# A change to a kernel

A Trainium2 kernel in raw Bass. Each change is traced through the code before it is run; then its result is given, and at the end why.

## The inputs

From the reference program:

~~~python
kernel_name = 'mk_dlrm_tower_d1_rec_r8_1a3c7e'
~~~

The reference program's inputs, by name, type and shape:

~~~text
dense_ctx: float32 [1024, 16]
ids: int32 [1024, 32]
tbl_0: float32 [12500, 64]
tbl_1: float32 [1000, 64]
tbl_2: float32 [1250, 64]
tbl_3: float32 [12500, 64]
tbl_4: float32 [1250, 64]
tbl_5: float32 [1250, 64]
tbl_6: float32 [125000, 64]
tbl_7: float32 [1250, 64]
tbl_8: float32 [1250, 64]
tbl_9: float32 [1250, 64]
tbl_10: float32 [1250, 64]
tbl_11: float32 [1250, 64]
tbl_12: float32 [1250, 64]
tbl_13: float32 [125000, 64]
tbl_14: float32 [12500, 64]
tbl_15: float32 [1250, 64]
tbl_16: float32 [125000, 64]
tbl_17: float32 [1250, 64]
tbl_18: float32 [1250, 64]
tbl_19: float32 [1000, 64]
tbl_20: float32 [12500, 64]
tbl_21: float32 [12500, 64]
tbl_22: float32 [12500, 64]
tbl_23: float32 [1000, 64]
tbl_24: float32 [1250, 64]
tbl_25: float32 [1250, 64]
tbl_26: float32 [12500, 64]
tbl_27: float32 [1000, 64]
tbl_28: float32 [1000, 64]
tbl_29: float32 [1000, 64]
tbl_30: float32 [1250, 64]
tbl_31: float32 [1250, 64]
W_top1: float32 [512, 512]
b_top1: float32 [512]
W_top2: float32 [512, 256]
b_top2: float32 [256]
W_top3: float32 [256, 1]
L0_rec_kernel: float32 [64, 496, 64]
~~~

## The kernel

This version passes the check below.

~~~python
import concourse.bass as bass
from concourse import mybir
from contextlib import ExitStack
BATCH, FIELDS, EMBED, DENSE = 1024, 32, 64, 16
H1, H2 = 512, 256
P = 128
PAIRS = FIELDS * (FIELDS - 1) // 2
HALVES = 2
HB = BATCH // HALVES
BT = HB // P
PACKS = FIELDS // 2
TILE_SUMS = P // 2
ZT = H1 // P
RAW = 8
XRING = 20
TRING = 3
PRING = 10
BURST = 4
KLOADS = ((1, 3), (4, 5), (6, 7), (8, 9), (10, 11), (12, 13), (14, 15))
UNITS = [(k, m) for k in range(1, PACKS) for m in range(k + k % 2)]
NU = len(UNITS)
UNIT_COLS = [EMBED if k == m else P for k, m in UNITS]
UNIT_COL = [sum(UNIT_COLS[:u]) for u in range(NU)]
KCOLS = sum(UNIT_COLS)
SUMS = [(u, n) for u, (k, m) in enumerate(UNITS) for n in range(1 if k == m else 2)]
NS = len(SUMS)
def z_slot(s):
    return s // TILE_SUMS, s % 4, s % TILE_SUMS // 4
BURSTS = [list(range(v, v + BURST)) for v in range(0, HALVES * NU, BURST)]
NB = len(BURSTS)
def packs_due(b):
    if b >= NB:
        return []
    top = [v // NU * PACKS + UNITS[v % NU][0] for v in (BURSTS[b][0] - 1, BURSTS[b][-1]) if v >= 0]
    return list(range(top[0] + 1 if len(top) > 1 else 0, top[-1] + 1))
def phases():
    out, at, flat = [], 0, [(h, s) for h in range(HALVES) for s in range(NS)]
    for b in range(NB + 2):
        ready = min(b, NB) * BURST
        phase = []
        while at < len(flat) and flat[at][0] * NU + SUMS[flat[at][1]][0] < ready:
            phase.append(flat[at])
            at += 1
            if flat[at - 1][1] % TILE_SUMS == TILE_SUMS - 1 or flat[at - 1][1] == NS - 1:
                break
        out.append(phase)
    return out
PHASES = phases()
while not PHASES[-1]:
    PHASES.pop()
PHASES_TO = {(h, s): sum(bool(q) for q in PHASES[:b + 1]) for b, phase in enumerate(PHASES) for h, s in phase}
UNIT_SUMMED = [PHASES_TO[v // NU, max(s for s, (u, _) in enumerate(SUMS) if u == v % NU)] for v in range(HALVES * NU)]
LAST_SUM = [min(NS, (t + 1) * TILE_SUMS) - 1 for t in range(ZT)]
PIECES = 4
MLP_AFTER = {NB // 2 + 2 + piece: piece for piece in range(PIECES)}
PIECE_BANKS = (2, 2, 2, 1)
PER_HALF = sum(PIECE_BANKS)
def piece_count(h, piece):
    return h * PER_HALF + sum(PIECE_BANKS[:piece + 1])
def turns():
    out = []
    for b, burst in enumerate(BURSTS):
        out += [("unit", v) for v in burst]
        if b in MLP_AFTER:
            out.append(("piece", (0, MLP_AFTER[b])))
    return out + [("piece", (1, piece)) for piece in range(PIECES)]
TURNS = turns()
TURN_OF = {who: a for a, who in enumerate(TURNS)}
def build(nc, ids, tables, kmat, dense, w1, b1, w2, b2, w3, sel, sel_dense, ident, y):
    fp32, i32 = mybir.dt.float32, mybir.dt.int32
    ALU, ACT = mybir.AluOpType, mybir.ActivationFunctionType
    ctx = ExitStack()
    with ctx:
        def sb(name, shape, dt=fp32):
            return ctx.enter_context(nc.sbuf_tensor(name, shape, dt))
        def sem(name):
            return ctx.enter_context(nc.semaphore(name))
        ids_sb = sb("ids_sb", [P, BATCH // P, FIELDS], i32)
        ident_sb = sb("ident_sb", [P, P])
        sel_sb = sb("sel_sb", [P, 62])
        sel_dense_sb = sb("sel_dense_sb", [P, 4, 32])
        w1_sb = sb("w1_sb", [P, ZT, H1])
        w2_sb = sb("w2_sb", [P, H1 // P, H2])
        w3_sb = sb("w3_sb", [P, H2 // P])
        b1_sb = sb("b1_sb", [P, H1 // P])
        b2_sb = sb("b2_sb", [P, H2 // P])
        dense_sb = sb("dense_sb", [P, BATCH])
        k_sb = sb("k_sb", [P, KCOLS])
        raw = sb("raw", [P, RAW, BT, 2, EMBED])
        xt = sb("xt", [P, XRING, HB])
        prod = sb("prod", [P, PRING, 2, HB])
        zt = sb("zt", [P, ZT, HB])
        h1 = sb("h1", [P, H1 // P, HB])
        h2 = sb("h2", [P, H2 // P, HB])
        y_sb = sb("y_sb", [1, BATCH])
        t_ps = ctx.enter_context(nc.psum_tensor("t_ps", [P, TRING, 2, HB], fp32))
        prep_ps = ctx.enter_context(nc.psum_tensor("prep_ps", [P, HB], fp32))
        z_ps = ctx.enter_context(nc.psum_tensor("z_ps", [P, HB], fp32))
        ids_in, ident_in, sel_in, weights_in = sem("ids_in"), sem("ident_in"), sem("sel_in"), sem("weights_in")
        k_in = [sem(f"k_in{n}") for n in range(len(KLOADS))]
        gathered = [sem(f"gathered{s}") for s in range(RAW)]
        transposed, x_copied = sem("transposed"), sem("x_copied")
        t_done, prod_done, summed, z_copied = sem("t_done"), sem("prod_done"), sem("summed"), sem("z_copied")
        layer_done, layer_copied, y_stored = sem("layer_done"), sem("layer_copied"), sem("y_stored")
        block = ctx.enter_context(nc.Block())
        def half_unit(v):
            h, u = divmod(v, NU)
            k, m = UNITS[u]
            return h, u, k, m
        @block.sync
        def _(sp):
            sp.dma_start(ids_sb[:], ids).then_inc(ids_in, 16)
            sp.dma_start(ident_sb[:], ident).then_inc(ident_in, 16)
            for n, (first, last) in enumerate(KLOADS):
                us = [u for u, (k, _) in enumerate(UNITS) if first <= k <= last]
                begin, end = UNIT_COL[us[0]], UNIT_COL[us[-1]] + UNIT_COLS[us[-1]]
                sp.dma_start(k_sb[:, begin:end], kmat[:, begin:end]).then_inc(k_in[n], 16)
        @block.gpsimd
        def _(pool):
            pool.wait_ge(ids_in, 16)
            for p in range(HALVES * PACKS):
                h, k = divmod(p, PACKS)
                if p >= RAW:
                    pool.wait_ge(transposed, p - RAW + 1)
                for f in range(2):
                    for t in range(BT):
                        nc.gpsimd.indirect_dma_start(
                            raw[:, p % RAW, t, f, :], None, tables[2 * k + f],
                            bass.IndirectOffsetOnAxis(ap=ids_sb[:, h * BT + t, 2 * k + f:2 * k + f + 1], axis=0),
                        ).then_inc(gathered[p % RAW], 16)
        @block.scalar
        def _(act):
            act.dma_start(sel_sb[:], sel).then_inc(sel_in, 16)
            act.dma_start(sel_dense_sb[:], sel_dense).then_inc(sel_in, 16)
            act.dma_start(dense_sb[:], dense).then_inc(sel_in, 16)
            for dst, src in ((w1_sb, w1), (w2_sb, w2), (w3_sb, w3), (b1_sb, b1), (b2_sb, b2)):
                act.dma_start(dst[:], src).then_inc(weights_in, 16)
            def copy_x(p):
                act.wait_ge(transposed, p + 1)
                if p >= XRING:
                    act.wait_ge(prod_done, NU)
                nc.scalar.activation(xt[:, p % XRING, :], prep_ps[:], ACT.Copy).then_inc(x_copied, 1)
            def copy_z(h, t):
                act.wait_ge(summed, PHASES_TO[h, LAST_SUM[t]])
                if h:
                    act.wait_ge(layer_done, piece_count(0, 1))
                nc.scalar.activation(zt[:, t, :], z_ps[:], ACT.Copy).then_inc(z_copied, 1)
            def copy_layer(h, piece):
                slot = TURN_OF["piece", (h, piece)] % TRING
                if h == 0 and piece == 0:
                    act.wait_ge(weights_in, 80)
                for n in range(PIECE_BANKS[piece]):
                    act.wait_ge(layer_done, piece_count(h, piece) - PIECE_BANKS[piece] + n + 1)
                    if piece < 2:
                        m = 2 * piece + n
                        nc.scalar.activation(h1[:, m, :], t_ps[:, slot, n, :], ACT.Relu,
                                             bias=b1_sb[:, m:m + 1]).then_inc(layer_copied, 1)
                    elif piece == 2:
                        nc.scalar.activation(h2[:, n, :], t_ps[:, slot, n, :], ACT.Relu,
                                             bias=b2_sb[:, n:n + 1]).then_inc(layer_copied, 1)
                    else:
                        nc.scalar.activation(y_sb[:, h * HB:(h + 1) * HB], t_ps[0:1, slot, 0, :],
                                             ACT.Copy).then_inc(layer_copied, 1)
                if piece == PIECES - 1:
                    act.wait_ge(layer_copied, piece_count(h, piece))
                    act.dma_start(y[:, h * HB:(h + 1) * HB], y_sb[:, h * HB:(h + 1) * HB]).then_inc(y_stored, 16)
            for p in packs_due(0):
                copy_x(p)
            for b in range(len(PHASES)):
                if b in MLP_AFTER:
                    copy_layer(0, MLP_AFTER[b])
                for p in packs_due(b + 1):
                    copy_x(p)
                for h, s in PHASES[b]:
                    if s in LAST_SUM:
                        copy_z(h, LAST_SUM.index(s))
            for piece in range(PIECES):
                copy_layer(1, piece)
            act.wait_ge(y_stored, 16 * HALVES)
        @block.vector
        def _(dve):
            def multiply(v):
                h, u, k, m = half_unit(v)
                slot, own = TURN_OF["unit", v] % TRING, v % PRING
                here = (h * PACKS + k) % XRING
                dve.wait_ge(x_copied, h * PACKS + k + 1)
                if v >= PRING:
                    dve.wait_ge(summed, UNIT_SUMMED[v - PRING])
                dve.wait_ge(t_done, v + 1)
                if m < k:
                    nc.vector.tensor_tensor(prod[:, own], t_ps[:, slot],
                                            xt[:, here:here + 1, :].broadcast_to([P, 2, HB]),
                                            ALU.mult).then_inc(prod_done, 1)
                else:
                    before = (h * PACKS + k - 1) % XRING
                    nc.vector.tensor_tensor(prod[EMBED:P, own, 0, :], t_ps[EMBED:P, slot, 0, :],
                                            xt[EMBED:P, before, :], ALU.mult)
                    nc.vector.tensor_tensor(prod[0:EMBED, own, 0, :], t_ps[0:EMBED, slot, 1, :],
                                            xt[0:EMBED, here, :], ALU.mult).then_inc(prod_done, 1)
            for v in range(HALVES * NU):
                multiply(v)
        @block.tensor
        def _(pe):
            def take_turn(a):
                if a >= TRING:
                    kind, who = TURNS[a - TRING]
                    if kind == "unit":
                        pe.wait_ge(prod_done, who + 1)
                    else:
                        pe.wait_ge(layer_copied, piece_count(*who))
                return a % TRING
            def transform(v):
                h, u, k, m = half_unit(v)
                slot = take_turn(TURN_OF["unit", v])
                pe.wait_ge(x_copied, h * PACKS + (k if m == k else m) + 1)
                if h == 0 and any(u == UNITS.index((first, 0)) for first, _ in KLOADS):
                    pe.wait_ge(k_in[[first for first, _ in KLOADS].index(k)], 16)
                cols = slice(UNIT_COL[u], UNIT_COL[u] + UNIT_COLS[u])
                if m < k:
                    x = (h * PACKS + m) % XRING
                    nc.tensor.matmul(t_ps[:, slot, 0, :], k_sb[0:EMBED, cols], xt[0:EMBED, x, :], start=True, stop=True)
                    nc.tensor.matmul(t_ps[:, slot, 1, :], k_sb[EMBED:P, cols], xt[EMBED:P, x, :],
                                     start=True, stop=True).then_inc(t_done, 1)
                else:
                    xa, xb = ((h * PACKS + kk) % XRING for kk in (k - 1, k))
                    nc.tensor.matmul(t_ps[EMBED:P, slot, 0, :], k_sb[0:EMBED, cols], xt[0:EMBED, xa, :],
                                     start=True, stop=True)
                    nc.tensor.matmul(t_ps[0:EMBED, slot, 1, :], k_sb[EMBED:P, cols], xt[EMBED:P, xb, :],
                                     start=True, stop=True).then_inc(t_done, 1)
            def transpose_pack(p):
                pe.wait_ge(gathered[p % RAW], 128 * (p // RAW + 1))
                if p:
                    pe.wait_ge(x_copied, p)
                for t in range(BT):
                    last = nc.tensor.transpose(prep_ps[:, t * P:(t + 1) * P], raw[:, p % RAW, t, :, :], ident_sb[:])
                last.then_inc(transposed, 1)
            def feature_sums(phase):
                h, s = phase[-1]
                pe.wait_ge(prod_done, h * NU + SUMS[s][0] + 1)
                for h, s in phase:
                    u, n = SUMS[s]
                    tile, group, pos = z_slot(s)
                    if s % TILE_SUMS == 0 and h * ZT + tile:
                        pe.wait_ge(z_copied, h * ZT + tile)
                    last_tile = tile == ZT - 1
                    last = nc.tensor.matmul(z_ps[32 * group:32 * group + 32, :], sel_sb[:, 30 - 2 * pos:62 - 2 * pos],
                                            prod[:, (h * NU + u) % PRING, n, :], start=(pos == 0),
                                            stop=(pos == 15 and not last_tile))
                if s == NS - 1:
                    for group in range(4):
                        last = nc.tensor.matmul(z_ps[32 * group:32 * group + 32, :], sel_dense_sb[:, group, :],
                                                dense_sb[:, h * HB:(h + 1) * HB], start=False, stop=True)
                last.then_inc(summed, 1)
            def layer(h, piece):
                slot = take_turn(TURN_OF["piece", (h, piece)])
                if piece == 0:
                    pe.wait_ge(z_copied, (h + 1) * ZT)
                    if h == 0:
                        pe.wait_ge(weights_in, 80)
                if piece < 2:
                    for n in range(2):
                        m = 2 * piece + n
                        for t in range(ZT):
                            last = nc.tensor.matmul(t_ps[:, slot, n, :], w1_sb[:, t, m * P:(m + 1) * P], zt[:, t, :],
                                                    start=(t == 0), stop=(t == ZT - 1))
                        last.then_inc(layer_done, 1)
                elif piece == 2:
                    for n in range(2):
                        for t in range(H1 // P):
                            if n == 0:
                                pe.wait_ge(layer_copied, h * PER_HALF + t + 1)
                            last = nc.tensor.matmul(t_ps[:, slot, n, :], w2_sb[:, t, n * P:(n + 1) * P], h1[:, t, :],
                                                    start=(t == 0), stop=(t == H1 // P - 1))
                        last.then_inc(layer_done, 1)
                else:
                    for t in range(H2 // P):
                        pe.wait_ge(layer_copied, h * PER_HALF + H1 // P + t + 1)
                        last = nc.tensor.matmul(t_ps[0:1, slot, 0, :], w3_sb[:, t:t + 1], h2[:, t, :],
                                                start=(t == 0), stop=(t == H2 // P - 1))
                    last.then_inc(layer_done, 1)
            pe.wait_ge(ident_in, 16)
            for p in packs_due(0):
                transpose_pack(p)
            pe.wait_ge(sel_in, 48)
            for b in range(len(PHASES)):
                if b < NB:
                    for v in BURSTS[b]:
                        transform(v)
                if b in MLP_AFTER:
                    layer(0, MLP_AFTER[b])
                for p in packs_due(b + 1):
                    transpose_pack(p)
                if PHASES[b]:
                    feature_sums(PHASES[b])
            for piece in range(PIECES):
                layer(1, piece)
def kernel(dense_ctx, ids, W_top1, b_top1, W_top2, b_top2, W_top3, L0_rec_kernel, **tables):
    import numpy as np
    import concourse.bacc as bacc
    from concourse.bass_utils import run_bass_kernel_spmd
    def pair(i, j):
        return i * (2 * FIELDS - 1 - i) // 2 + (j - i - 1)
    k_epf = np.ascontiguousarray(np.asarray(L0_rec_kernel).transpose(2, 1, 0))
    w1 = np.asarray(W_top1)
    kmat = np.zeros((P, KCOLS), k_epf.dtype)
    w1_rows = np.zeros((ZT, P, H1), w1.dtype)
    sel = np.zeros((P, 62), np.float32)
    sel[:EMBED, 30] = 1
    sel[EMBED:, 31] = 1
    sel_dense = np.zeros((P, 4, 32), np.float32)
    for u, (k, m) in enumerate(UNITS):
        col = UNIT_COL[u]
        if m < k:
            for a in range(2):
                for c in range(2):
                    kmat[a * EMBED:(a + 1) * EMBED, col + c * EMBED:col + (c + 1) * EMBED] = \
                        k_epf[:, pair(2 * m + a, 2 * k + c)]
        else:
            kmat[:EMBED, col:col + EMBED] = k_epf[:, pair(2 * k - 2, 2 * k - 1)]
            kmat[EMBED:, col:col + EMBED] = k_epf[:, pair(2 * k, 2 * k + 1)].T
    for s, (u, n) in enumerate(SUMS):
        k, m = UNITS[u]
        tile, group, pos = z_slot(s)
        row = 32 * group + 2 * pos
        for c in range(2):
            p = pair(2 * m + n, 2 * k + c) if m < k else (pair(2 * k, 2 * k + 1), pair(2 * k - 2, 2 * k - 1))[c]
            w1_rows[tile, row + c] = w1[p]
    for d in range(DENSE):
        group, r = divmod(d, 4)
        sel_dense[d, group, 28 + r] = 1
        w1_rows[ZT - 1, 32 * group + 28 + r] = w1[PAIRS + d]
    dense = np.zeros((P, BATCH), np.asarray(dense_ctx).dtype)
    dense[:DENSE] = np.asarray(dense_ctx).T
    def tiles(a):
        a = np.asarray(a)
        return np.ascontiguousarray(a.reshape(-1, P, a.shape[1]).transpose(1, 0, 2))
    arrays = {
        "ids": np.ascontiguousarray(np.asarray(ids).reshape(BATCH // P, P, FIELDS).transpose(1, 0, 2)),
        "kmat": kmat,
        "dense": dense,
        "w1": np.ascontiguousarray(w1_rows.transpose(1, 0, 2)),
        "b1": np.ascontiguousarray(np.asarray(b_top1).reshape(-1, P).T),
        "w2": tiles(W_top2),
        "b2": np.ascontiguousarray(np.asarray(b_top2).reshape(-1, P).T),
        "w3": np.ascontiguousarray(np.asarray(W_top3).reshape(-1, P).T),
        "sel": sel,
        "sel_dense": sel_dense,
        "ident": np.eye(P, dtype=np.float32),
    }
    for f in range(FIELDS):
        arrays[f"tbl_{f}"] = np.ascontiguousarray(tables[f"tbl_{f}"])
    nc = bacc.Bacc("TRN2", target_bir_lowering=False, num_devices=1)
    aps = {n: nc.dram_tensor(n, a.shape, mybir.dt.from_np(a.dtype), kind="ExternalInput").ap()
           for n, a in arrays.items()}
    y = nc.dram_tensor("y", (1, BATCH), mybir.dt.float32, kind="ExternalOutput").ap()
    build(nc, tables=[aps.pop(f"tbl_{f}") for f in range(FIELDS)], y=y, **aps)
    r = run_bass_kernel_spmd(nc, [arrays], core_ids=[0])
    return r.results[0]["y"].reshape(BATCH, 1)
~~~

## The check

Each version is built for the chip and then run in the instruction-level simulator with its race detector on. The run must end, and the outputs must be finite and agree with the reference within bounds. A version can fail by a data race, a semaphore race, a deadlock, NaN or inf, wrong values, a read of memory that it has not written, or a refusal by the build. The simulator fills memory that was never written with NaN and refuses most reads of bytes that still belong to an earlier tile. The race detector takes semaphore waits and drains, with what follows from them, as order. Queue order serves between TensorE's matmuls and transposes, except in the row-tile case below; on another engine it does not order a compute instruction's write after an earlier compute instruction's read, whatever the distance. It also counts as data races, when nothing orders them, two engines on one PSUM bank and 32-partition quadrant, reads included; two matmuls from different row tiles of one tiling mode into one bank and quadrant; and two Pool instructions in which different Q7 cores both read or both write the same 16 partitions, the cores being counted from each operand's start partition. A wait on an engine's compute instruction covers its earlier compute instructions. Most reads of SBUF or PSUM bytes last written under another tensor's name are refused, padding included.

## Change 1, to the kernel above

~~~diff
--- before.py
+++ after.py
@@ -5,65 +5,65 @@
 H1, H2 = 512, 256
 P = 128
 PAIRS = FIELDS * (FIELDS - 1) // 2
-HALVES = 2
-HB = BATCH // HALVES
-BT = HB // P
+QUARTERS = 4
+QB = BATCH // QUARTERS
+BT = QB // P
 PACKS = FIELDS // 2
-TILE_SUMS = P // 2
-ZT = H1 // P
-RAW = 8
-XRING = 20
+W = 2 * QB
+ZT = 2
+RAW = 16
+XRING = 2 * PACKS
 TRING = 3
-PRING = 10
+PRING = 8
 BURST = 4
-KLOADS = ((1, 3), (4, 5), (6, 7), (8, 9), (10, 11), (12, 13), (14, 15))
-UNITS = [(k, m) for k in range(1, PACKS) for m in range(k + k % 2)]
+UNITS = [(k, tuple(range(m, min(m + 2, k)))) for k in range(1, PACKS) for m in range(0, k, 2)]
 NU = len(UNITS)
-UNIT_COLS = [EMBED if k == m else P for k, m in UNITS]
-UNIT_COL = [sum(UNIT_COLS[:u]) for u in range(NU)]
-KCOLS = sum(UNIT_COLS)
-SUMS = [(u, n) for u, (k, m) in enumerate(UNITS) for n in range(1 if k == m else 2)]
-NS = len(SUMS)
-def z_slot(s):
-    return s // TILE_SUMS, s % 4, s % TILE_SUMS // 4
-BURSTS = [list(range(v, v + BURST)) for v in range(0, HALVES * NU, BURST)]
-NB = len(BURSTS)
+NB = NU // BURST
+TILE_BURSTS = NB // ZT
+PACK_COL = [P * (k * (k - 1) // 2) + EMBED * (k // 2) for k in range(PACKS + 1)]
+KCOLS = PACK_COL[PACKS]
+def weight_cols(k, m):
+    begin = PACK_COL[k] + P * m
+    return slice(begin, begin + (EMBED if m == k else P))
+def burst_sums(b):
+    sums = [(u, n) for u in range(b * BURST, (b + 1) * BURST) for n in range(2)]
+    return sorted(sums, key=lambda un: un[1] == 1 and len(UNITS[un[0]][1]) == 1)
+Z_SLOT = {un: (b // TILE_BURSTS, at % 4, 2 * (b % TILE_BURSTS) + at // 4)
+          for b in range(NB) for at, un in enumerate(burst_sums(b))}
+FREE = [Z_SLOT[u, 1] for u, (_, ms) in enumerate(UNITS) if len(ms) == 1]
+FREE_GROUPS = sorted({(t, g) for t, g, _ in FREE})
 def packs_due(b):
-    if b >= NB:
+    q, at = divmod(b, NB)
+    if q >= QUARTERS:
         return []
-    top = [v // NU * PACKS + UNITS[v % NU][0] for v in (BURSTS[b][0] - 1, BURSTS[b][-1]) if v >= 0]
-    return list(range(top[0] + 1 if len(top) > 1 else 0, top[-1] + 1))
-def phases():
-    out, at, flat = [], 0, [(h, s) for h in range(HALVES) for s in range(NS)]
-    for b in range(NB + 2):
-        ready = min(b, NB) * BURST
-        phase = []
-        while at < len(flat) and flat[at][0] * NU + SUMS[flat[at][1]][0] < ready:
-            phase.append(flat[at])
-            at += 1
-            if flat[at - 1][1] % TILE_SUMS == TILE_SUMS - 1 or flat[at - 1][1] == NS - 1:
-                break
-        out.append(phase)
-    return out
-PHASES = phases()
-while not PHASES[-1]:
-    PHASES.pop()
-PHASES_TO = {(h, s): sum(bool(q) for q in PHASES[:b + 1]) for b, phase in enumerate(PHASES) for h, s in phase}
-UNIT_SUMMED = [PHASES_TO[v // NU, max(s for s, (u, _) in enumerate(SUMS) if u == v % NU)] for v in range(HALVES * NU)]
-LAST_SUM = [min(NS, (t + 1) * TILE_SUMS) - 1 for t in range(ZT)]
+    last = UNITS[at * BURST + BURST - 1][0]
+    due = [k for k in range(PACKS) if k <= last and (at == 0 or k > UNITS[at * BURST - 1][0])]
+    if at == 0 and q:
+        due = due[2:]
+    due = [q * PACKS + k for k in due]
+    if at == NB - 1 and q < QUARTERS - 1:
+        due += [(q + 1) * PACKS, (q + 1) * PACKS + 1]
+    return due
+def before_sums(b):
+    return packs_due(b)[:1] if b > NB else []
+def after_sums(b):
+    return packs_due(b)[len(before_sums(b)):]
 PIECES = 4
-MLP_AFTER = {NB // 2 + 2 + piece: piece for piece in range(PIECES)}
+PIECE_BURST = 2
 PIECE_BANKS = (2, 2, 2, 1)
-PER_HALF = sum(PIECE_BANKS)
-def piece_count(h, piece):
-    return h * PER_HALF + sum(PIECE_BANKS[:piece + 1])
+PER_QUARTER = sum(PIECE_BANKS)
+def piece_after(b):
+    q, at = divmod(b, NB)
+    return (q - 1, at - PIECE_BURST) if q and 0 <= at - PIECE_BURST < PIECES else None
+def piece_count(q, piece):
+    return q * PER_QUARTER + sum(PIECE_BANKS[:piece + 1])
 def turns():
     out = []
-    for b, burst in enumerate(BURSTS):
-        out += [("unit", v) for v in burst]
-        if b in MLP_AFTER:
-            out.append(("piece", (0, MLP_AFTER[b])))
-    return out + [("piece", (1, piece)) for piece in range(PIECES)]
+    for b in range(QUARTERS * NB):
+        out += [("unit", b * BURST + n) for n in range(BURST)]
+        if piece_after(b):
+            out.append(("piece", piece_after(b)))
+    return out + [("piece", (QUARTERS - 1, piece)) for piece in range(PIECES)]
 TURNS = turns()
 TURN_OF = {who: a for a, who in enumerate(TURNS)}
 def build(nc, ids, tables, kmat, dense, w1, b1, w2, b2, w3, sel, sel_dense, ident, y):
@@ -78,8 +78,8 @@
         ids_sb = sb("ids_sb", [P, BATCH // P, FIELDS], i32)
         ident_sb = sb("ident_sb", [P, P])
         sel_sb = sb("sel_sb", [P, 62])
-        sel_dense_sb = sb("sel_dense_sb", [P, 4, 32])
-        w1_sb = sb("w1_sb", [P, ZT, H1])
+        sel_dense_sb = sb("sel_dense_sb", [P, len(FREE_GROUPS), 32])
+        w1_sb = sb("w1_sb", [P, 2 * ZT, H1])
         w2_sb = sb("w2_sb", [P, H1 // P, H2])
         w3_sb = sb("w3_sb", [P, H2 // P])
         b1_sb = sb("b1_sb", [P, H1 // P])
@@ -87,117 +87,121 @@
         dense_sb = sb("dense_sb", [P, BATCH])
         k_sb = sb("k_sb", [P, KCOLS])
         raw = sb("raw", [P, RAW, BT, 2, EMBED])
-        xt = sb("xt", [P, XRING, HB])
-        prod = sb("prod", [P, PRING, 2, HB])
-        zt = sb("zt", [P, ZT, HB])
-        h1 = sb("h1", [P, H1 // P, HB])
-        h2 = sb("h2", [P, H2 // P, HB])
+        xt = sb("xt", [P, XRING, QB])
+        prod = sb("prod", [P, PRING, 4, QB])
+        zt = sb("zt", [P, ZT, W])
+        h1 = sb("h1", [P, H1 // P, QB])
+        h2 = sb("h2", [P, H2 // P, QB])
         y_sb = sb("y_sb", [1, BATCH])
-        t_ps = ctx.enter_context(nc.psum_tensor("t_ps", [P, TRING, 2, HB], fp32))
-        prep_ps = ctx.enter_context(nc.psum_tensor("prep_ps", [P, HB], fp32))
-        z_ps = ctx.enter_context(nc.psum_tensor("z_ps", [P, HB], fp32))
+        t_ps = ctx.enter_context(nc.psum_tensor("t_ps", [P, TRING, 4, QB], fp32))
+        prep_ps = ctx.enter_context(nc.psum_tensor("prep_ps", [P, QB], fp32))
+        z_ps = ctx.enter_context(nc.psum_tensor("z_ps", [P, W], fp32))
         ids_in, ident_in, sel_in, weights_in = sem("ids_in"), sem("ident_in"), sem("sel_in"), sem("weights_in")
-        k_in = [sem(f"k_in{n}") for n in range(len(KLOADS))]
+        k_in = [sem(f"k_in{k}") for k in range(PACKS)]
         gathered = [sem(f"gathered{s}") for s in range(RAW)]
         transposed, x_copied = sem("transposed"), sem("x_copied")
         t_done, prod_done, summed, z_copied = sem("t_done"), sem("prod_done"), sem("summed"), sem("z_copied")
         layer_done, layer_copied, y_stored = sem("layer_done"), sem("layer_copied"), sem("y_stored")
         block = ctx.enter_context(nc.Block())
-        def half_unit(v):
-            h, u = divmod(v, NU)
-            k, m = UNITS[u]
-            return h, u, k, m
         @block.sync
         def _(sp):
             sp.dma_start(ids_sb[:], ids).then_inc(ids_in, 16)
-            sp.dma_start(ident_sb[:], ident).then_inc(ident_in, 16)
-            for n, (first, last) in enumerate(KLOADS):
-                us = [u for u, (k, _) in enumerate(UNITS) if first <= k <= last]
-                begin, end = UNIT_COL[us[0]], UNIT_COL[us[-1]] + UNIT_COLS[us[-1]]
-                sp.dma_start(k_sb[:, begin:end], kmat[:, begin:end]).then_inc(k_in[n], 16)
+            sp.dma_start(sel_sb[:], sel).then_inc(sel_in, 16)
+            sp.dma_start(sel_dense_sb[:], sel_dense).then_inc(sel_in, 16)
+            for k in range(1, PACKS):
+                if k >= 4:
+                    sp.wait_ge(transposed, k - 3)
+                cols = slice(PACK_COL[k], PACK_COL[k + 1])
+                sp.dma_start(k_sb[:, cols], kmat[:, cols]).then_inc(k_in[k], 16)
         @block.gpsimd
         def _(pool):
             pool.wait_ge(ids_in, 16)
-            for p in range(HALVES * PACKS):
-                h, k = divmod(p, PACKS)
+            for p in range(QUARTERS * PACKS):
+                q, k = divmod(p, PACKS)
                 if p >= RAW:
                     pool.wait_ge(transposed, p - RAW + 1)
                 for f in range(2):
                     for t in range(BT):
                         nc.gpsimd.indirect_dma_start(
                             raw[:, p % RAW, t, f, :], None, tables[2 * k + f],
-                            bass.IndirectOffsetOnAxis(ap=ids_sb[:, h * BT + t, 2 * k + f:2 * k + f + 1], axis=0),
+                            bass.IndirectOffsetOnAxis(ap=ids_sb[:, q * BT + t, 2 * k + f:2 * k + f + 1], axis=0),
                         ).then_inc(gathered[p % RAW], 16)
         @block.scalar
         def _(act):
-            act.dma_start(sel_sb[:], sel).then_inc(sel_in, 16)
-            act.dma_start(sel_dense_sb[:], sel_dense).then_inc(sel_in, 16)
+            act.dma_start(ident_sb[:], ident).then_inc(ident_in, 16)
             act.dma_start(dense_sb[:], dense).then_inc(sel_in, 16)
-            for dst, src in ((w1_sb, w1), (w2_sb, w2), (w3_sb, w3), (b1_sb, b1), (b2_sb, b2)):
-                act.dma_start(dst[:], src).then_inc(weights_in, 16)
+            def load_weights():
+                for dst, src in ((w1_sb, w1), (w2_sb, w2), (w3_sb, w3), (b1_sb, b1), (b2_sb, b2)):
+                    act.dma_start(dst[:], src).then_inc(weights_in, 16)
             def copy_x(p):
                 act.wait_ge(transposed, p + 1)
                 if p >= XRING:
-                    act.wait_ge(prod_done, NU)
+                    act.wait_ge(prod_done, (p // PACKS - 1) * NU)
                 nc.scalar.activation(xt[:, p % XRING, :], prep_ps[:], ACT.Copy).then_inc(x_copied, 1)
-            def copy_z(h, t):
-                act.wait_ge(summed, PHASES_TO[h, LAST_SUM[t]])
-                if h:
-                    act.wait_ge(layer_done, piece_count(0, 1))
+            def copy_z(q, t):
+                act.wait_ge(summed, q * NB + (t + 1) * TILE_BURSTS)
+                if q:
+                    act.wait_ge(layer_done, piece_count(q - 1, 1))
                 nc.scalar.activation(zt[:, t, :], z_ps[:], ACT.Copy).then_inc(z_copied, 1)
-            def copy_layer(h, piece):
-                slot = TURN_OF["piece", (h, piece)] % TRING
-                if h == 0 and piece == 0:
+            def copy_layer(q, piece):
+                slot = TURN_OF["piece", (q, piece)] % TRING
+                if q == 0 and piece == 0:
                     act.wait_ge(weights_in, 80)
                 for n in range(PIECE_BANKS[piece]):
-                    act.wait_ge(layer_done, piece_count(h, piece) - PIECE_BANKS[piece] + n + 1)
+                    act.wait_ge(layer_done, piece_count(q, piece) - PIECE_BANKS[piece] + n + 1)
                     if piece < 2:
                         m = 2 * piece + n
-                        nc.scalar.activation(h1[:, m, :], t_ps[:, slot, n, :], ACT.Relu,
+                        nc.scalar.activation(h1[:, m, :], t_ps[:, slot, 2 * n, :], ACT.Relu,
                                              bias=b1_sb[:, m:m + 1]).then_inc(layer_copied, 1)
                     elif piece == 2:
-                        nc.scalar.activation(h2[:, n, :], t_ps[:, slot, n, :], ACT.Relu,
+                        nc.scalar.activation(h2[:, n, :], t_ps[:, slot, 2 * n, :], ACT.Relu,
                                              bias=b2_sb[:, n:n + 1]).then_inc(layer_copied, 1)
                     else:
-                        nc.scalar.activation(y_sb[:, h * HB:(h + 1) * HB], t_ps[0:1, slot, 0, :],
+                        nc.scalar.activation(y_sb[:, q * QB:(q + 1) * QB], t_ps[0:1, slot, 0, :],
                                              ACT.Copy).then_inc(layer_copied, 1)
                 if piece == PIECES - 1:
-                    act.wait_ge(layer_copied, piece_count(h, piece))
-                    act.dma_start(y[:, h * HB:(h + 1) * HB], y_sb[:, h * HB:(h + 1) * HB]).then_inc(y_stored, 16)
+                    act.wait_ge(layer_copied, piece_count(q, piece))
+                    act.dma_start(y[:, q * QB:(q + 1) * QB], y_sb[:, q * QB:(q + 1) * QB]).then_inc(y_stored, 16)
             for p in packs_due(0):
                 copy_x(p)
-            for b in range(len(PHASES)):
-                if b in MLP_AFTER:
-                    copy_layer(0, MLP_AFTER[b])
-                for p in packs_due(b + 1):
+            for b in range(QUARTERS * NB + 1):
+                if piece_after(b):
+                    copy_layer(*piece_after(b))
+                for p in before_sums(b + 1):
                     copy_x(p)
-                for h, s in PHASES[b]:
-                    if s in LAST_SUM:
-                        copy_z(h, LAST_SUM.index(s))
+                if b and b % TILE_BURSTS == 0:
+                    copy_z(*divmod(b // TILE_BURSTS - 1, ZT))
+                for p in after_sums(b + 1):
+                    copy_x(p)
+                if b == TILE_BURSTS:
+                    load_weights()
             for piece in range(PIECES):
-                copy_layer(1, piece)
-            act.wait_ge(y_stored, 16 * HALVES)
+                copy_layer(QUARTERS - 1, piece)
+            act.wait_ge(y_stored, 16 * QUARTERS)
         @block.vector
         def _(dve):
             def multiply(v):
-                h, u, k, m = half_unit(v)
+                q, u = divmod(v, NU)
+                k, ms = UNITS[u]
                 slot, own = TURN_OF["unit", v] % TRING, v % PRING
-                here = (h * PACKS + k) % XRING
-                dve.wait_ge(x_copied, h * PACKS + k + 1)
-                if v >= PRING:
-                    dve.wait_ge(summed, UNIT_SUMMED[v - PRING])
+                here, before = (q * PACKS + k) % XRING, (q * PACKS + k - 1) % XRING
+                if ms[0] == 0:
+                    dve.wait_ge(x_copied, q * PACKS + k + 1)
+                if v >= PRING and v % BURST == 0:
+                    dve.wait_ge(summed, v // BURST - 1)
                 dve.wait_ge(t_done, v + 1)
-                if m < k:
+                if len(ms) == 2:
                     nc.vector.tensor_tensor(prod[:, own], t_ps[:, slot],
-                                            xt[:, here:here + 1, :].broadcast_to([P, 2, HB]),
+                                            xt[:, here:here + 1, :].broadcast_to([P, 4, QB]),
                                             ALU.mult).then_inc(prod_done, 1)
                 else:
-                    before = (h * PACKS + k - 1) % XRING
-                    nc.vector.tensor_tensor(prod[EMBED:P, own, 0, :], t_ps[EMBED:P, slot, 0, :],
+                    nc.vector.tensor_tensor(prod[:, own, 0:4:2, :], t_ps[:, slot, 0:4:2, :],
+                                            xt[:, here:here + 1, :].broadcast_to([P, 2, QB]), ALU.mult)
+                    nc.vector.tensor_tensor(prod[EMBED:P, own, 1, :], t_ps[EMBED:P, slot, 1, :],
                                             xt[EMBED:P, before, :], ALU.mult)
-                    nc.vector.tensor_tensor(prod[0:EMBED, own, 0, :], t_ps[0:EMBED, slot, 1, :],
+                    nc.vector.tensor_tensor(prod[0:EMBED, own, 1, :], t_ps[0:EMBED, slot, 3, :],
                                             xt[0:EMBED, here, :], ALU.mult).then_inc(prod_done, 1)
-            for v in range(HALVES * NU):
+            for v in range(QUARTERS * NU):
                 multiply(v)
         @block.tensor
         def _(pe):
@@ -210,71 +214,79 @@
                         pe.wait_ge(layer_copied, piece_count(*who))
                 return a % TRING
             def transform(v):
-                h, u, k, m = half_unit(v)
+                q, u = divmod(v, NU)
+                k, ms = UNITS[u]
                 slot = take_turn(TURN_OF["unit", v])
-                pe.wait_ge(x_copied, h * PACKS + (k if m == k else m) + 1)
-                if h == 0 and any(u == UNITS.index((first, 0)) for first, _ in KLOADS):
-                    pe.wait_ge(k_in[[first for first, _ in KLOADS].index(k)], 16)
-                cols = slice(UNIT_COL[u], UNIT_COL[u] + UNIT_COLS[u])
-                if m < k:
-                    x = (h * PACKS + m) % XRING
-                    nc.tensor.matmul(t_ps[:, slot, 0, :], k_sb[0:EMBED, cols], xt[0:EMBED, x, :], start=True, stop=True)
-                    nc.tensor.matmul(t_ps[:, slot, 1, :], k_sb[EMBED:P, cols], xt[EMBED:P, x, :],
-                                     start=True, stop=True).then_inc(t_done, 1)
-                else:
-                    xa, xb = ((h * PACKS + kk) % XRING for kk in (k - 1, k))
-                    nc.tensor.matmul(t_ps[EMBED:P, slot, 0, :], k_sb[0:EMBED, cols], xt[0:EMBED, xa, :],
+                if ms[-1] >= k - 2:
+                    pe.wait_ge(x_copied, q * PACKS + (ms[-1] if len(ms) == 2 else k) + 1)
+                if q == 0 and ms[0] == 0:
+                    pe.wait_ge(k_in[k], 16)
+                for i, m in enumerate(ms):
+                    cols, x = weight_cols(k, m), (q * PACKS + m) % XRING
+                    nc.tensor.matmul(t_ps[:, slot, i, :], k_sb[0:EMBED, cols], xt[0:EMBED, x, :], start=True, stop=True)
+                    last = nc.tensor.matmul(t_ps[:, slot, 2 + i, :], k_sb[EMBED:P, cols], xt[EMBED:P, x, :],
+                                            start=True, stop=True)
+                if len(ms) == 1:
+                    cols = weight_cols(k, k)
+                    xa, xb = ((q * PACKS + kk) % XRING for kk in (k - 1, k))
+                    nc.tensor.matmul(t_ps[EMBED:P, slot, 1, :], k_sb[0:EMBED, cols], xt[0:EMBED, xa, :],
                                      start=True, stop=True)
-                    nc.tensor.matmul(t_ps[0:EMBED, slot, 1, :], k_sb[EMBED:P, cols], xt[EMBED:P, xb, :],
-                                     start=True, stop=True).then_inc(t_done, 1)
+                    last = nc.tensor.matmul(t_ps[0:EMBED, slot, 3, :], k_sb[EMBED:P, cols], xt[EMBED:P, xb, :],
+                                            start=True, stop=True)
+                last.then_inc(t_done, 1)
             def transpose_pack(p):
-                pe.wait_ge(gathered[p % RAW], 128 * (p // RAW + 1))
+                pe.wait_ge(gathered[p % RAW], 32 * BT * (p // RAW + 1))
                 if p:
                     pe.wait_ge(x_copied, p)
                 for t in range(BT):
                     last = nc.tensor.transpose(prep_ps[:, t * P:(t + 1) * P], raw[:, p % RAW, t, :, :], ident_sb[:])
                 last.then_inc(transposed, 1)
-            def feature_sums(phase):
-                h, s = phase[-1]
-                pe.wait_ge(prod_done, h * NU + SUMS[s][0] + 1)
-                for h, s in phase:
-                    u, n = SUMS[s]
-                    tile, group, pos = z_slot(s)
-                    if s % TILE_SUMS == 0 and h * ZT + tile:
-                        pe.wait_ge(z_copied, h * ZT + tile)
-                    last_tile = tile == ZT - 1
-                    last = nc.tensor.matmul(z_ps[32 * group:32 * group + 32, :], sel_sb[:, 30 - 2 * pos:62 - 2 * pos],
-                                            prod[:, (h * NU + u) % PRING, n, :], start=(pos == 0),
-                                            stop=(pos == 15 and not last_tile))
-                if s == NS - 1:
-                    for group in range(4):
-                        last = nc.tensor.matmul(z_ps[32 * group:32 * group + 32, :], sel_dense_sb[:, group, :],
-                                                dense_sb[:, h * HB:(h + 1) * HB], start=False, stop=True)
+            def feature_sums(b):
+                q, at = divmod(b, NB)
+                pe.wait_ge(prod_done, (b + 1) * BURST)
+                if at % TILE_BURSTS == 0 and b:
+                    pe.wait_ge(z_copied, b // TILE_BURSTS)
+                for u, n in burst_sums(at):
+                    tile, group, pos = Z_SLOT[u, n]
+                    rows, weights = slice(32 * group, 32 * group + 32), sel_sb[:, 30 - 2 * pos:62 - 2 * pos]
+                    own = (q * NU + u) % PRING
+                    if n == 0 or len(UNITS[u][1]) == 2:
+                        last = nc.tensor.matmul(z_ps[rows, :], weights, prod[:, own, 2 * n:2 * n + 2, :],
+                                                start=(pos == 0), stop=(pos == 15 and (tile, group) not in FREE_GROUPS))
+                    else:
+                        last = nc.tensor.matmul(z_ps[rows, 0:QB], weights, prod[:, own, 2, :],
+                                                start=False, stop=False)
+                if at % TILE_BURSTS == TILE_BURSTS - 1:
+                    for n, (tile, group) in enumerate(FREE_GROUPS):
+                        if tile == at // TILE_BURSTS:
+                            last = nc.tensor.matmul(z_ps[32 * group:32 * group + 32, QB:W], sel_dense_sb[:, n, :],
+                                                    dense_sb[:, q * QB:(q + 1) * QB], start=False, stop=True)
                 last.then_inc(summed, 1)
-            def layer(h, piece):
-                slot = take_turn(TURN_OF["piece", (h, piece)])
+            def layer(q, piece):
+                slot = take_turn(TURN_OF["piece", (q, piece)])
                 if piece == 0:
-                    pe.wait_ge(z_copied, (h + 1) * ZT)
-                    if h == 0:
+                    pe.wait_ge(z_copied, (q + 1) * ZT)
+                    if q == 0:
                         pe.wait_ge(weights_in, 80)
                 if piece < 2:
                     for n in range(2):
                         m = 2 * piece + n
-                        for t in range(ZT):
-                            last = nc.tensor.matmul(t_ps[:, slot, n, :], w1_sb[:, t, m * P:(m + 1) * P], zt[:, t, :],
-                                                    start=(t == 0), stop=(t == ZT - 1))
+                        for t in range(2 * ZT):
+                            last = nc.tensor.matmul(t_ps[:, slot, 2 * n, :], w1_sb[:, t, m * P:(m + 1) * P],
+                                                    zt[:, t // 2, t % 2 * QB:(t % 2 + 1) * QB],
+                                                    start=(t == 0), stop=(t == 2 * ZT - 1))
                         last.then_inc(layer_done, 1)
                 elif piece == 2:
                     for n in range(2):
                         for t in range(H1 // P):
                             if n == 0:
-                                pe.wait_ge(layer_copied, h * PER_HALF + t + 1)
-                            last = nc.tensor.matmul(t_ps[:, slot, n, :], w2_sb[:, t, n * P:(n + 1) * P], h1[:, t, :],
+                                pe.wait_ge(layer_copied, q * PER_QUARTER + t + 1)
+                            last = nc.tensor.matmul(t_ps[:, slot, 2 * n, :], w2_sb[:, t, n * P:(n + 1) * P], h1[:, t, :],
                                                     start=(t == 0), stop=(t == H1 // P - 1))
                         last.then_inc(layer_done, 1)
                 else:
                     for t in range(H2 // P):
-                        pe.wait_ge(layer_copied, h * PER_HALF + H1 // P + t + 1)
+                        pe.wait_ge(layer_copied, q * PER_QUARTER + H1 // P + t + 1)
                         last = nc.tensor.matmul(t_ps[0:1, slot, 0, :], w3_sb[:, t:t + 1], h2[:, t, :],
                                                 start=(t == 0), stop=(t == H2 // P - 1))
                     last.then_inc(layer_done, 1)
@@ -282,18 +294,20 @@
             for p in packs_due(0):
                 transpose_pack(p)
             pe.wait_ge(sel_in, 48)
-            for b in range(len(PHASES)):
-                if b < NB:
-                    for v in BURSTS[b]:
+            for b in range(QUARTERS * NB + 1):
+                if b < QUARTERS * NB:
+                    for v in range(b * BURST, (b + 1) * BURST):
                         transform(v)
-                if b in MLP_AFTER:
-                    layer(0, MLP_AFTER[b])
-                for p in packs_due(b + 1):
+                if piece_after(b):
+                    layer(*piece_after(b))
+                for p in before_sums(b + 1):
                     transpose_pack(p)
-                if PHASES[b]:
-                    feature_sums(PHASES[b])
+                if b:
+                    feature_sums(b - 1)
+                for p in after_sums(b + 1):
+                    transpose_pack(p)
             for piece in range(PIECES):
-                layer(1, piece)
+                layer(QUARTERS - 1, piece)
 def kernel(dense_ctx, ids, W_top1, b_top1, W_top2, b_top2, W_top3, L0_rec_kernel, **tables):
     import numpy as np
     import concourse.bacc as bacc
@@ -303,32 +317,32 @@
     k_epf = np.ascontiguousarray(np.asarray(L0_rec_kernel).transpose(2, 1, 0))
     w1 = np.asarray(W_top1)
     kmat = np.zeros((P, KCOLS), k_epf.dtype)
-    w1_rows = np.zeros((ZT, P, H1), w1.dtype)
+    w1_rows = np.zeros((2 * ZT, P, H1), w1.dtype)
     sel = np.zeros((P, 62), np.float32)
     sel[:EMBED, 30] = 1
     sel[EMBED:, 31] = 1
-    sel_dense = np.zeros((P, 4, 32), np.float32)
-    for u, (k, m) in enumerate(UNITS):
-        col = UNIT_COL[u]
-        if m < k:
-            for a in range(2):
+    sel_dense = np.zeros((P, len(FREE_GROUPS), 32), np.float32)
+    for u, (k, ms) in enumerate(UNITS):
+        for n in range(2):
+            tile, group, pos = Z_SLOT[u, n]
+            row = 32 * group + 2 * pos
+            for i, m in enumerate(ms):
+                begin = weight_cols(k, m).start
                 for c in range(2):
-                    kmat[a * EMBED:(a + 1) * EMBED, col + c * EMBED:col + (c + 1) * EMBED] = \
-                        k_epf[:, pair(2 * m + a, 2 * k + c)]
-        else:
-            kmat[:EMBED, col:col + EMBED] = k_epf[:, pair(2 * k - 2, 2 * k - 1)]
-            kmat[EMBED:, col:col + EMBED] = k_epf[:, pair(2 * k, 2 * k + 1)].T
-    for s, (u, n) in enumerate(SUMS):
-        k, m = UNITS[u]
-        tile, group, pos = z_slot(s)
-        row = 32 * group + 2 * pos
-        for c in range(2):
-            p = pair(2 * m + n, 2 * k + c) if m < k else (pair(2 * k, 2 * k + 1), pair(2 * k - 2, 2 * k - 1))[c]
-            w1_rows[tile, row + c] = w1[p]
+                    p = pair(2 * m + n, 2 * k + c)
+                    kmat[n * EMBED:(n + 1) * EMBED, begin + c * EMBED:begin + (c + 1) * EMBED] = k_epf[:, p]
+                    w1_rows[2 * tile + i, row + c] = w1[p]
+            if len(ms) == 1 and n == 0:
+                cols = weight_cols(k, k)
+                above, within = pair(2 * k - 2, 2 * k - 1), pair(2 * k, 2 * k + 1)
+                kmat[:EMBED, cols] = k_epf[:, above]
+                kmat[EMBED:, cols] = k_epf[:, within].T
+                w1_rows[2 * tile + 1, row] = w1[within]
+                w1_rows[2 * tile + 1, row + 1] = w1[above]
     for d in range(DENSE):
-        group, r = divmod(d, 4)
-        sel_dense[d, group, 28 + r] = 1
-        w1_rows[ZT - 1, 32 * group + 28 + r] = w1[PAIRS + d]
+        tile, group, pos = FREE[d // 2]
+        sel_dense[d, FREE_GROUPS.index((tile, group)), 2 * pos + d % 2] = 1
+        w1_rows[2 * tile + 1, 32 * group + 2 * pos + d % 2] = w1[PAIRS + d]
     dense = np.zeros((P, BATCH), np.asarray(dense_ctx).dtype)
     dense[:DENSE] = np.asarray(dense_ctx).T
     def tiles(a):
~~~

### Trace

1. Hunks in diff order.
   - Constants: four quarters of QB=256, BT=2, W=512, ZT=2, RAW=16, XRING=32, PRING=8, units that carry up to two packs `ms`, new `Z_SLOT`, `FREE`, `packs_due` and piece placement.
   - Tensors: `sel_dense_sb`, `w1_sb`, `xt`, `prod`, `zt`, `h1`, `h2`, `t_ps`, `prep_ps`, `z_ps`; one `k_in` per pack.
   - Sync: the sel loads move here and the k loads wait on `transposed`. Pool: quarter indices.
   - Scalar: the ident load, late weights, new `copy_x`/`copy_z` waits and order.
   - Vector: four-plane multiply, three operations for a single unit.
   - Tensor: `transform`, `feature_sums(b)`, `layer`, loop order.
   - Host: `kmat`, `w1_rows`, `sel_dense`.

2. Units. Pack k gives ceil(k/2) units, so NU=64, NB=16 and TILE_BURSTS=8. Single units (odd k) are u=0,3,8,15,24,35,48,63. Burst sums are 8, with a single's n=1 sorted last. Burst 0 has u0 and u3 at at=6,7, giving slots (0,2,1) and (0,3,1). The others land at group 3: tile 0 pos 5,7,13; tile 1 pos 1,9,15. That is 8 free slots of two rows, exactly 16 dense features, and FREE_GROUPS is (0,2),(0,3),(1,3).

3. Space. `KCOLS` = 128*120+64*8 = 15872, or 63488 bytes. With `raw` 16384, `xt` 32768, `prod` 32768, `w1_sb` 8192 and the rest, SBUF comes to about 178 KB, well below 208 KiB. PSUM: `t_ps` 12288, `prep_ps` 1024, `z_ps` 2048, total 15360 of 16384. Could `z_ps` begin at 13312 and straddle a bank? The printed lines do not give the allocator's padding for a half-bank tensor, and the Trainium skill does not say. If each tensor takes whole banks, the count is exactly 8. This stays an open risk.

4. Banks in a turn slot. One slot is 4096 bytes: planes 0,1 in one bank, 2,3 in the next. `t_ps[:, slot, i, :]` comes from row tile 0, `2 + i` from row tile 64. The diagonal writes plane 1 from `k_sb[0:EMBED]` and plane 3 from `k_sb[EMBED:P]`. Do two row tiles meet in a bank? No: each bank gets one row tile from the units. Plane 1's `start=True` clears bits of plane 0, but that one is a finished single matmul and its data stays, per the Trainium skill's PSUM page.

5. Z accumulation. pos 0 occurs in bursts 0 and 8 at at=0..3. Every such entry is full width, since the singles' n=1 sit at 6 or 7, so `start` clears and then sets all 512 columns of its quadrant. A later `z_ps[rows, 0:QB]` adds on set bits; the dense matmul on `QB:W` adds as well. Group (0,2) gets no `stop` over columns 0:QB. Does this matter? On the chip it does not: the PSUM page states that last_mm has no observable effect there; and the dense matmul on `QB:W`, in the same 32 rows, ends with `stop=True` ahead of `summed`. All z matmuls use K=128, so one row tile.

6. Values. For a pair, planes 0,1 are field 2m with packs m,m+1; planes 2,3 the odd field. Sum n reads `2*n:2*n+2`, giving half i, and the host writes `w1_rows[2*tile+i, row+c]`. For a single, n=0 reads planes 0 and 1. Plane 1 upper partitions hold fields 2k-2,2k-1 (sel column 31, row+1 = `above`). The lower hold the transposed K on field 2k+1 times field 2k (row = `within`). n=1 reads plane 2 alone; plane 3 of `prod`, possibly never written, is not read. Dense fills the vacant half 1 with the matching w1 rows. The layer reads `zt[:, t // 2, t % 2 * QB...]` for w1 index t, which agrees.

7. Vector writes. `0:4:2` covers planes 0 and 2; the two half-partition operations cover plane 1 entirely. Operand start partitions agree (64 with 64, 0 with 0). One input is PSUM and one SBUF, which is legal. `prod_done` on the last covers the earlier ones.

8. Prod ring. v=8 waits `summed` >= 1, after burst 0's sums; v=9..11 need the same; v=252 waits 62, burst 61, which used slots 4..7. Those are 252%8=4 onward: match. Could this block? `feature_sums(0)` runs in iteration 1, before transforms of burst 2. At burst b the needed count is b-1, reached in iteration b-1. Closed.

9. Packs. Due: b=0 [0..3], 1 [4,5], 2 [6], 3 [7], 4 [8], ..., 14 [15], 15 [16,17], 16 [18,19]. Order is consecutive, so `x_copied` and `transposed` counts identify packs. PE and Activation use the same order: piece, before, sums/copy_z, after. `transpose_pack` waits `x_copied` p; the previous copy never stands behind a later sum. For p=32 `copy_x` waits `prod_done` 64, p=48 waits 128; both are met before iterations 30 and 46. `prod_done` implies `t_done`, so the PE reads of the old xt slot are covered too.

10. The removed xt waits in `transform`. For even k the last unit waits pack k-1; for odd k the pair (k-3,k-2) waits k-2 and the single waits k. Units without a wait reach at most k-3, already awaited with an earlier k. Each quarter opens with k=1 waiting q*16+2. Vector waits at `ms[0] == 0` for k, and `before` is older. Ordered.

11. z copies. b=8: `copy_z(0,0)` waits 8, and `feature_sums(7)` runs in iteration 8. b=64 gives (3,1), waiting 64, the final sum. `feature_sums(8)` waits `z_copied` 1. Layer pieces run at at=2..5: piece 0 of q waits 2(q+1), met at b=16(q+1). `copy_z(q,0)` at 16q+8 waits for pieces 0 and 1 of q-1, already issued. `h1` rewriting waits a `layer_done` later than the old readers. Pieces write plane `2 * n`, one bank each.

12. Loads. `gathered` gets 4 DMAs, 64 per use, and `32 * BT` is 64; reuse waits `transposed` p-15. The k load waits `transposed` k-3, while PE transposes pack k before transforming it: no cycle. `sel_in` gets 48 from two queues and the wait is for the full sum. Weights go out after b=8, needed at b=18, with wait 80. `y_stored` is 64.

13. Slot reuse: `take_turn` waits the reader of turn a-3, a unit or a piece, before any write. `prep_ps` has the transposed/x_copied handshake. Loop ends: `packs_due(65)` is [] and `piece_after(64)` is None.

14. Weighing. No race, cycle or wrong index emerged. The riskiest new access is the mixed-width accumulation in `z_ps`, closed by the sorted `burst_sums` and `start=(pos == 0)`. The half-bank `prep_ps` ahead of `z_ps` remains the one doubt. A pass is expected.

Verdict before the run: it passes the check (chance of passing: 82 in 100).

### Result

The version passed the check. It also gave the right result on a Trainium2 chip.

## Why change 1 passed

A near version failed with a data race:

~~~text
PsumBankConflict: PSUM bank conflict (core 0): PE WRITE(prep_ps) and the earlier Activation READ(prep_ps) both use PSUM bank 6, partitions 0-31, and nothing orders them: the earlier instruction is Activation instruction #3 and engine PE is only synchronized with Activation instructions through #0.
Prior Instruction I-906 : ACT Activation wait:S[transposed]>=1 out=[dt.float32@xt_set:[[8192, 128], [1, 256]]] in=[dt.float32@prep_ps_set:[[512, 128], [1, 256]], 0, 1, 0] func=ActivationFunctionType.Copy  update:S[x_copied]++1
[cut]
~~~

From that version to this one (the hunks that bear on the fault; 4 others are left out):

~~~diff
--- before.py
+++ after.py
@@ -91,5 +95,5 @@
         y_sb = sb("y_sb", [1, BATCH])
         t_ps = ctx.enter_context(nc.psum_tensor("t_ps", [P, TRING, 4, QB], fp32))
-        prep_ps = ctx.enter_context(nc.psum_tensor("prep_ps", [P, 2, QB], fp32))
+        prep_ps = ctx.enter_context(nc.psum_tensor("prep_ps", [P, QB], fp32))
         z_ps = ctx.enter_context(nc.psum_tensor("z_ps", [P, W], fp32))
         ids_in, ident_in, sel_in, weights_in = sem("ids_in"), sem("ident_in"), sem("sel_in"), sem("weights_in")
@@ -134,5 +138,5 @@
                 if p >= XRING:
                     act.wait_ge(prod_done, (p // PACKS - 1) * NU)
-                nc.scalar.activation(xt[:, p % XRING, :], prep_ps[:, p % 2, :], ACT.Copy).then_inc(x_copied, 1)
+                nc.scalar.activation(xt[:, p % XRING, :], prep_ps[:], ACT.Copy).then_inc(x_copied, 1)
             def copy_z(q, t):
                 act.wait_ge(summed, q * NB + (t + 1) * TILE_BURSTS)
@@ -235,8 +237,8 @@
             def transpose_pack(p):
                 pe.wait_ge(gathered[p % RAW], 32 * BT * (p // RAW + 1))
-                if p >= 2:
-                    pe.wait_ge(x_copied, p - 1)
+                if p:
+                    pe.wait_ge(x_copied, p)
                 for t in range(BT):
-                    last = nc.tensor.transpose(prep_ps[:, p % 2, t * P:(t + 1) * P], raw[:, p % RAW, t, :, :], ident_sb[:])
+                    last = nc.tensor.transpose(prep_ps[:, t * P:(t + 1) * P], raw[:, p % RAW, t, :, :], ident_sb[:])
                 last.then_inc(transposed, 1)
             def feature_sums(b):
~~~

The delicate place is the single transposition bank. `prep_ps` is 256 fp32 wide, and `transpose_pack` has `if p: pe.wait_ge(x_copied, p)`. So the transposes of pack p start only after Activation has copied packs 0 to p-1. `act.wait_ge(transposed, p + 1)` orders the other direction.

The near version declared `[P, 2, QB]`: 2*256*4 = 2048 bytes, exactly one bank, with halves picked by `p % 2`. Its wait was `x_copied, p - 1`, and only for `p >= 2`. That order protects the half being reused, not the bank. The message's Activation read has `wait:S[transposed]>=1`, so it is the copy of pack 0. The PE instruction is cut; the write is likely a transpose of pack 1, which has no `x_copied` wait.

The deciding rule, stated in the check and the message and supported by the Trainium skill's PSUM page, goes by bank and 32-partition quadrant; disjoint columns do not help. The copy order around the sums does not stop two loops from meeting in that bank; the restored wait does.

Elsewhere, `burst_sums` sorts each narrow sum last, so every `start=(pos == 0)` covers all 512 columns before anything accumulates. The pass in the simulator and the right result on the chip agree with this.

The trace in hindsight. The forecast was right. The line that decides the near case is in step 9, "`transpose_pack` waits `x_copied` p", repeated in step 13 as the "transposed/x_copied handshake". Neither step says that this wait must guard the whole bank. Step 5 closes the mixed-width sums: pos 0 falls in bursts 0 and 8 at places 0 to 3, while the narrow sums sit at 6 or 7. Step 3 left the placement of `z_ps` after the 1024-byte `prep_ps` open, since the allocator is not printed; the pass settles that the build accepts it and that no conflict follows. Its totals hold on recount: 15872 columns and 15360 PSUM bytes.

To carry over. When a PSUM staging buffer between TensorE and Activation is resized or split, check which bank each half lies in and that the writer waits for the latest copy out of that bank, not merely the latest copy of its own half.
